# A change to a kernel

A Trainium2 kernel in raw Bass. Each change is traced through the code before it is run; then its result is given, and at the end why.

## The inputs

The reference program's inputs, by name, type and shape:

~~~text
x: float32 [16, 512, 256]
adj: int32 [16, 512, 512]
L0_gnn_Wq: float32 [256, 256]
L0_gnn_Wk: float32 [256, 256]
L0_gnn_Wv: float32 [256, 256]
L0_gnn_Wg: float32 [256, 512]
L0_gnn_bg: float32 [256]
L0_ffn_router_w: float32 [256, 8]
L0_ffn_Wg: float32 [8, 256, 512]
L0_ffn_Wu: float32 [8, 256, 512]
L0_ffn_Wd: float32 [8, 512, 256]
L0_ffn_Sg: float32 [256, 512]
L0_ffn_Su: float32 [256, 512]
L0_ffn_Sd: float32 [512, 256]
~~~

## The kernel

This version passes the check below. Parts that the changes do not touch are left out, as marked.

~~~python
from contextlib import ExitStack
import concourse.bass as bass
from concourse import mybir
P = 128
F32 = mybir.dt.float32
F32R = mybir.dt.float32r
BF16 = mybir.dt.bfloat16
I32 = mybir.dt.int32
U32 = mybir.dt.uint32
ALU = mybir.AluOpType
ACT = mybir.ActivationFunctionType
AX_X = mybir.AxisListType.X
LN_EPS = 1e-5
MASKED = -1e30
BLOCK = 512
XW = 256 + 4
UNIT_AT = {"R0": 2, "G0": 3, "G1": 5, "C0": 8, "C1": 9, "P0": 10, "P1": 11, "Z0": 12, "Z1": 13,
           "Q0": 14, "K0": 15, "V0": 17, "Q1": 18, "K1": 20, "V1": 21, "M0": 22, "M1": 23,
           "X0": 24, "X1": 25, "L0": 27, "T0": 29}
ACT_AT = {"tanh": 16, "exp": 2}
DVE_AT = {"mark": 0, "weigh": 2, "place": 3, "stat": 4, "var": 5, "norm1": 6, "xn0": 7, "xn1": 8, "bias0": 11,
          "bias1": 14, "gate": 17, "x1": 18, "stat2": 19, "var2": 20, "xn2": 22, "norm0": 24, "choose": 31}
POOL_AT = {"rstd": 5, "scatter": 6, "diff": 13, "x1": 14, "rstd2": 20}
HIGH_ON_DVE = {0, 8, 16, 24}
def attention_phase(nc, sems, x, adj, wqkv, wgate, bg, router_w, xn_dram, x1_dram, xt2_dram, xg_dram,
                    ident, msum, xn2, idx, s_scat, region):
    NB, N, D = x.shape
    NT = N // P
    NH = 8
    DK = D // NH
    KF = D // P
    HPT = P // DK
    SCALE = float(DK) ** -0.5
    E = router_w.shape[1]
    AHEAD = 2
    LAG = 3
    POS = NH * NT
    VW = 2 * DK + 2
    ctx = ExitStack()
    with ctx:
        def sb(name, shape, dt=F32):
            return ctx.enter_context(nc.sbuf_tensor(name, shape, dt))
        def sem(name):
            return sems.enter_context(nc.semaphore(name))
        banks = [ctx.enter_context(nc.psum_tensor(f"bank{i}", [P, 512], F32)) for i in range(8)]
        S = banks[0:2]
        T = banks[2:4]
        C = banks[4]
        BT = banks[5]
        G = banks[6:8]
# ... lines 51 to 59 left out
        QH, QL, KH, KL = range(4)
        qk = sb("qk", [P, KF, 4, N], F32R)
        stack = sb("stack", [P, NH, 2, N], F32R)
        SR = 3 * DK
# ... lines 64 to 156 left out
        RT_MAX = NT
        RT_IX = RT_MAX + NT
        RT_EF = RT_IX + 1
        RT_OH = RT_EF + 1
        RT_MB = RT_OH + 1
        RT_DL = RT_MB + 1
        RT_MSD = RT_DL + 1
        RT_EA = RT_MSD + 1
        RT_W0 = RT_EA + 1
        RT_W1 = RT_W0 + 3
        RT_MS = RT_W1 + 1
        RT_PICK = RT_MS + 1
        RT_SLOT = RT_PICK + 1
        RT_IDX = RT_SLOT + 1
        RT = RT_IDX
# ... lines 172 to 176 left out
        UNITS = {p: name for name, p in sorted(UNIT_AT.items(), key=lambda x: x[1])}
        ORDER = list(UNITS.values())
        NU = len(ORDER)
        HI = [u for u in ORDER if u[0] in "PQKVC"]
# ... lines 181 to 183 left out
        def late(b):
            return b >= 2 if isinstance(b, int) else True
        def unit(b, name):
            return (b + 1) * NU + ORDER.index(name)
        def bank(par, name):
            return G[(par * NU + ORDER.index(name)) % 2]
        def hi_index(b, name):
            return (b + 1) * len(HI) + HI.index(name)
# ... lines 192 to 201 left out
        def ahead(b, h, att, pre):
            return (b, h + AHEAD, att) if h + AHEAD < NH else (b + 1, h + AHEAD - NH, pre)
        def behind(b, p, lag, att):
            if p >= lag:
                return b, p - lag, att
            before = att if not isinstance(b, int) else 0 < b <= NB
            return b - 1, p - lag + POS, before
        def f32(t):
            return t.bitcast(F32)
        @block.sync
        def _(sp):
# ... lines 213 to 219 left out
            def body(b, par, att, pre, post):
                B = b + 1
                A = b - 1
                if pre:
                    if not isinstance(B, int) or B > 0:
                        sp.wait_ge(g_full, unit(b - 1, "P1") + 1)
                        sp.wait_ge(s_xnst, B * 16)
                    sp.dma_start(xn[:, :, :], x_t[bass.ds(B, 1)].rearrange("o p i d -> p (o i) d")
                                 if not isinstance(B, int) else x_t[B]).then_inc(s_x, 16)
                    sp.wait_ge(s_bias, B * 2)
                    sp.dma_start(adj_i[:, :, :], (adj_t[B] if isinstance(B, int) else
                                 adj_t[bass.ds(B, 1)].rearrange("o p i n -> p (o i) n"))[:, 0:2]).then_inc(s_adj, 16)
                if post:
                    sp.wait_ge(s_d, A * 2)
                    sp.wait_ge(s_xnst, A * 16 + 16)
                    dyn = not isinstance(A, int)
                    sp.dma_start(xp[:, :, :], x_t[bass.ds(A, 1)].rearrange("o p i d -> p (o i) d")
                                 if dyn else x_t[A]).then_inc(s_xp, 16)
                    sp.dma_start(xnp[:, :, :], xn_t[bass.ds(A, 1)].rearrange("o p i d -> p (o i) d")
                                 if dyn else xn_t[A]).then_inc(s_xp, 16)
                for h in range(NH):
                    if h == 2 and pre:
                        sp.wait_ge(s_xn, B * NT + NT)
                        sp.dma_start(xn_t[B] if isinstance(B, int) else
                                     xn_t[bass.ds(B, 1)].rearrange("o p i d -> p (o i) d"),
                                     xn[:, :, :]).then_inc(s_xnst, 16)
                    if h == 3 and pre:
                        sp.wait_ge(s_bias, B * 2 + 1)
                        sp.dma_start(adj_i[:, :, :], (adj_t[B] if isinstance(B, int) else
                                     adj_t[bass.ds(B, 1)].rearrange("o p i n -> p (o i) n"))[:, 2:4]).then_inc(s_adj, 16)
                    gb, gh, there = ahead(b, h, att, pre)
                    if there:
                        sp.wait_ge(s_done, (gb * NH + gh) * (NT + 1) + NT + 1)
                        sp.dma_start(f32(stack[SR:SR + 2, gh, 0, :]).rearrange("t (i c) -> t i c", c=P),
                                     f32(row[:, gh % 4, :])).then_inc(s_row[gh], 16)
                    for r in {4: [0, 1], 5: [2, 3], 6: [4, 5], 7: [6, 7]}.get(h, []):
                        if not pre:
                            continue
                        if att:
                            sp.wait_ge(t_full, b * POS + r * NT + NT)
                            sp.nop().then_inc(s_held_sp, 1)
                        m, j = r // HPT, r % HPT
                        sp.wait_ge(g_free, unit(b, "K0" if m == 0 else "K1") + 1)
                        for rows, (a, c) in enumerate([(QH, KH), (QL, KH), (QH, KL)]):
                            sp.dma_start(f32(stack[DK * rows:DK * rows + DK, r, :, :]),
                                         f32(qk[DK * j:DK * j + DK, m, a:c + 1:c - a, :])).then_inc(s_ref[r], 16)
                    dyn = not isinstance(A, int)
                    if h == 6 and post:
                        sp.wait_ge(s_mix, A * 2 + 2)
                        sp.dma_start(x1_t[bass.ds(A, 1)].rearrange("o p i d -> p (o i) d")
                                     if dyn else x1_t[A], x1[:, :, :]).then_inc(s_st, 16)
                    if h == 7 and post:
                        sp.wait_ge(g_free, unit(b, "X1") + 1)
                        sp.dma_start(xt2_dram[bass.ds(A, 1)].rearrange("o p c -> p (o c)")
                                     if dyn else xt2_dram[A],
                                     z[:, :, :].rearrange("p i d -> p (i d)")).then_inc(s_st, 16)
# ... lines 276 to 278 left out
        def _(pe):
# ... lines 280 to 289 left out
            def do_unit(b, par, name):
                B, A = b + 1, b - 1
# ... lines 292 to 423 left out
        def _(act):
# ... lines 425 to 430 left out
            def evacuate(b, par, name):
                B, A = b + 1, b - 1
# ... lines 433 to 471 left out
            def body(b, par, att, pre, post):
                A = b - 1
                for h in range(NH):
                    for t in range(NT):
                        p = h * NT + t
                        if p - 1 in UNITS:
                            name = UNITS[p - 1]
                            if name[0] in "ZGR":
                                pass
                            elif has(b, name, att, pre, post):
                                evacuate(b, par, name)
                            else:
                                act.wait_ge(g_full, unit(b, name) + 1)
                                if name in HI:
                                    act.wait_ge(g_hi, hi_index(b, name))
                                else:
                                    act.wait_ge(g_free, unit(b, name))
                                act.nop().then_inc(g_hi if name in HI else g_free, 1)
                        if att:
                            n = b * POS + p
                            act.wait_ge(t_full, n + 1)
                            if not isinstance(b, int) or b > 0 or p >= 4:
                                act.wait_ge(p_lo, n - 3)
                            act.activation(pf[p % 4][:, :], T[p % 2][:, :], ACT.Exp, scale=SCALE).then_inc(p_exp, 1)
                        eb, ep, was = behind(b, p, 1, att)
                        if was and ep not in HIGH_ON_DVE:
                            n = eb * POS + ep
                            act.wait_ge(p_exp, n + 1)
                            act.wait_ge(p_hi, n)
                            if not isinstance(eb, int) or eb > 0 or ep >= 4:
                                act.wait_ge(pv, n - 3)
                            act.activation(ph[ep % 4][:, :], pf[ep % 4][:, :], ACT.Copy).then_inc(p_hi, 1)
                        if p == ACT_AT["tanh"] and post:
                            act.wait_ge(g_free, unit(b, "Z1") + 1)
                            act.activation(z[:, :, :], z[:, :, :], ACT.Tanh, scale=0.5).then_inc(s_z, 1)
                        if p == ACT_AT["exp"] and late(b):
                            second_choice(b - 2)
                        eb, ep, was = behind(b, p, NT + LAG - 1, att)
                        if was and t == (NT + LAG - 1) % NT:
                            eh = ep // NT
                            act.wait_ge(pv, eb * POS + eh * NT + NT)
                            if not (isinstance(eb, int) and eb == 0 and eh < 2):
                                act.wait_ge(b_full, eb * NH + eh - 1)
                            act.activation(ct[eh % 2][0:2 * DK + 1, :], C[0:2 * DK + 1, :], ACT.Copy).then_inc(s_ct, 1)
                        eb, ep, was = behind(b, p, 2 * NT + 1, att)
                        if was and t == 1:
                            eh = ep // NT
                            act.wait_ge(b_full, eb * NH + eh + 1)
                            if eh % 4 == 0:
                                act.wait_ge(s_norm, eb * 6)
                            act.activation(cb[:, eh, :, 0:2 * DK + 1],
                                           BT[:, 0:NT * VW].rearrange("p (i w) -> p i w", w=VW)[:, :, 0:2 * DK + 1],
                                           ACT.Copy).then_inc(b_free, 1)
# ... lines 525 to 527 left out
        def _(dve):
# ... lines 529 to 547 left out
            def low(b, par, name):
                B, A = b + 1, b - 1
# ... lines 550 to 582 left out
            def skip(b, name):
# ... lines 584 to 588 left out
                dve.nop().then_inc(g_free, 1)
            def statistics(src, st, s, base):
                dve.wait_ge(s, base)
                for i in range(NT):
                    dve.bn_stats(st[:, i, :], src[:, i, :]).then_inc(s, 1)
            def variance(st, m, va, s, base):
                dve.wait_ge(s, base + NT)
                dve.nop().then_inc(s_held_dve, 1)
                for i in range(NT):
                    dve.bn_aggr(m[:, i, :], st[:, i, :]).then_inc(s, 1)
                dve.wait_ge(s, base + 2 * NT)
                dve.tensor_scalar(va[:, :], m[:, :, 1], LN_EPS, None, ALU.add).then_inc(s, 1)
            def normalise(half, b):
                hs = slice(4 * half, 4 * half + 4)
                base = b * 6 + 3 * half
                dve.wait_ge(b_free, b * NH + 4 * half + 4)
                dve.wait_ge(s_norm, base)
                dve.reciprocal(rden[:, hs, :], cb[:, hs, :, 2 * DK]).then_inc(s_norm, 1)
                cv = c_tok[:, :, :].rearrange("p i (h d) -> p h i d", d=DK)[:, hs]
                dve.tensor_tensor(cv, cb[:, hs, :, 0:DK], cb[:, hs, :, DK:2 * DK], ALU.add).then_inc(s_norm, 1)
                dve.wait_ge(s_norm, base + 2)
                dve.tensor_tensor(cv, cv, rden[:, hs, :].rearrange("p h (i o) -> p h i o", o=1)
                                  .to_broadcast([P, 4, NT, DK]), ALU.mult).then_inc(s_norm, 1)
# ... lines 612 to 666 left out
            def body(b, par, att, pre, post):
                B, A = b + 1, b - 1
# ... lines 669 to 780 left out
        def _(pool):
            for m in (ident, ident_b):
                pool.memset(m[:, :], 0.0).then_inc(s_const, 1)
            pool.memset(below[:, :], 1.0).then_inc(s_const, 1)
            pool.memset(ones_b[:, :], 1.0).then_inc(s_const, 1)
            pool.memset(mhalf[:, :], -0.5).then_inc(s_half, 1)
            pool.wait_ge(s_const, 4)
            for m in (ident, ident_b):
                pool.affine_select(out=m[:, :], in_=m[:, :], compare_op=ALU.not_equal, fill=1.0, base=0,
                                   pattern=[[-1, P]], channel_multiplier=1).then_inc(s_const, 1)
            pool.affine_select(out=below[:, :], in_=below[:, :], compare_op=ALU.is_gt, fill=0.0, base=0,
                               pattern=[[1, P]], channel_multiplier=-1).then_inc(s_const, 1)
            pool.iota(iota_i[:, :], [[1, E]], base=0, channel_multiplier=0).then_inc(s_const, 1)
            pool.iota(tok_i[:, :], [[P, NT]], base=0, channel_multiplier=1).then_inc(s_const, 1)
            pool.wait_ge(s_half, 1)
            def scatter(A, j):
                if j == 0:
                    pool.wait_ge(s_rt, A * RT + RT_IDX)
                    pool.nop().then_inc(s_held_pool, 1)
                i, k = j // 2, j % 2
                pool.indirect_dma_start(
                    out=xg_dram, out_offset=bass.IndirectOffsetOnAxis(ap=idx[:, i, k:k + 1], axis=0),
                    in_=xn2[:, i, :], in_offset=None).then_inc(s_scat, 16)
            def body(b, par, att, pre, post):
                B, A = b + 1, b - 1
                for p in range(POS):
                    if (b >= 2 if isinstance(b, int) else True) and 0 <= p - POOL_AT["scatter"] < 2 * NT:
                        scatter(b - 2, p - POOL_AT["scatter"])
                    if pre and p == POOL_AT["rstd"]:
                        pool.wait_ge(s_stat, B * (2 * NT + 1) + 2 * NT + 1)
                        pool.wait_ge(s_xn, B * NT)
                        pool.tensor_tensor(rstd[:, :], vr[:, :], mhalf[:, :], ALU.pow).then_inc(s_rstd, 1)
                    if post and p in (POOL_AT["diff"], POOL_AT["x1"]):
                        pool.wait_ge(s_norm, A * 6 + 6)
                        pool.wait_ge(s_xp, A * 32 + 32)
                        if p == POOL_AT["diff"]:
                            pool.wait_ge(g_free, (b) * NU)
                            pool.tensor_tensor(diff[:, :, :], xnp[:, :, :], c_tok[:, :, :], ALU.subtract).then_inc(s_d, 1)
                        else:
                            pool.wait_ge(s_st, A * 32)
                            pool.wait_ge(s_xn2, A * NT)
                            pool.tensor_tensor(x1[:, :, :], xp[:, :, :], c_tok[:, :, :], ALU.add).then_inc(s_d, 1)
                    if post and p == POOL_AT["rstd2"]:
                        pool.wait_ge(s_stat2, A * (2 * NT + 1) + 2 * NT + 1)
                        pool.tensor_tensor(rstd2[:, :], vr2[:, :], mhalf[:, :], ALU.pow).then_inc(s_rstd2, 1)
                    if att:
                        n = b * POS + p
                        pool.wait_ge(p_hi, n + 1)
                        if not isinstance(b, int) or b > 0 or p >= 4:
                            pool.wait_ge(pv, n - 3)
                        pool.tensor_tensor(pl[p % 4][:, :], pf[p % 4][:, :], f32(ph[p % 4][:, :]),
                                           ALU.subtract).then_inc(p_lo, 1)
            iterations(pool, body)
def ffn_phase(nc, sems, w_dram, xt2_dram, x1_dram, xg_dram, out, ident, msum, xn2, idx, s_scat, nb, region,
              experts, inter):
    D = out.shape[1]
    TOKENS = nb * BLOCK
    KF = D // P
    MT = inter // P
    NT = BLOCK // P
    SH = nb
    NR = (2 * TOKENS + experts * (BLOCK - 1)) // BLOCK
    NBLK = SH + NR
    GU = 2 * KF * inter
    WC = GU + MT * D
    CH = WC // 3
    assert CH == KF * inter == MT * D
    assert SH % 2 == 0 and NR % 2 == 1
    MAXB = TOKENS // BLOCK
    W0, W1, WE, WT = D, D + 1, D + 2, D + 3
    UNUSED = experts * region
    ctx = ExitStack()
    with ctx:
        def sb(name, shape, dt=F32):
            return ctx.enter_context(nc.sbuf_tensor(name, shape, dt))
        def sem(name):
            return sems.enter_context(nc.semaphore(name))
        banks = [ctx.enter_context(nc.psum_tensor(f"fbank{i}", [P, 512], F32)) for i in range(8)]
        GB, UB, TB, OB = banks[0:2], banks[2:4], banks[4:6], banks[6:8]
        raw = [sb(f"raw{s}", [P, WC]) for s in range(2)]
        wh = [sb(f"wh{s}", [P, WC], F32R) for s in range(2)]
        wl = [sb(f"wl{s}", [P, WC], F32R) for s in range(2)]
        xb = [sb(f"xb{s}", [P, NT, XW]) for s in range(2)]
        x1b = [sb(f"x1b{s}", [P, NT, D]) for s in range(2)]
        xh = [sb(f"xh{s}", [P, KF, BLOCK], F32R) for s in range(2)]
        xl = [sb(f"xl{s}", [P, KF, BLOCK], F32R) for s in range(2)]
        sg = [sb(f"sg{s}", [P, BLOCK]) for s in range(2)]
        am = [sb(f"am{s}", [P, BLOCK]) for s in range(2)]
        ah = [sb(f"ah{s}", [P, MT, BLOCK], F32R) for s in range(2)]
        al = [sb(f"al{s}", [P, MT, BLOCK], F32R) for s in range(2)]
        yb = [sb(f"yb{s}", [P, NT, D]) for s in range(2)]
        fones = sb("fones", [P, P], BF16)
        pad = sb("pad", [P, NT, XW])
        padi = sb("padi", [P, NT], I32)
        cnt = sb("cnt", [P, experts])
        ki = sb("ki", [P, MAXB], I32)
        kf_ = sb("kf_", [P, MAXB])
        cmp = sb("cmp", [P, experts, MAXB])
        nblk = sb("nblk", [P, experts])
        ones_e = sb("ones_e", [P, experts])
        cum = sb("cum", [P, experts])
        base = sb("base", [P, experts])
        ei = sb("ei", [P, experts], I32)
        ef = sb("eft", [P, experts])
        est = sb("est", [P, experts])
        shift = sb("shift", [P, experts])
        ji = sb("ji", [P, NR], I32)
        jf = sb("jf", [P, NR])
        ge0 = sb("ge0", [P, NR, experts])
        ge1 = sb("ge1", [P, NR, experts])
        jr = sb("jr", [P, NR])
        rows = sb("rows", [P, NR, experts])
        tef = sb("tef", [P, NR])
        trf = sb("trf", [P, NR])
        tab_e = sb("tab_e", [P, NR], I32)
        tab_r = sb("tab_r", [P, NR], I32)
        toff = sb("toff", [P, experts, NT], I32)
        tofff = sb("tofff", [P, experts, NT])
        tstart = sb("tstart", [P, experts])
        tidx = sb("tidx", [P, experts, NT], U32)
        own = sb("own", [P, 1])
        wa = sb("wa", [P, NT])
        wb = sb("wb", [P, NT])
        wt = [sb(f"wt{s}", [P, NT]) for s in range(2)]
        ix = [sb(f"ix{s}", [P, NT], U32) for s in range(2)]
        s_k = sem("s_k")
        s_cnt = sem("s_cnt")
        s_tb = sem("s_tb")
        s_pad = sem("s_pad")
        s_tail = sem("s_tail")
        s_raws = [sem(f"s_raws{t}") for t in range(3)]
        s_raw = [sem(f"s_raw{s}") for s in range(2)]
        s_xb = [sem(f"s_xb{s}") for s in range(2)]
        s_x1b = [sem(f"s_x1b{s}") for s in range(2)]
        s_yb = [sem(f"s_yb{s}") for s in range(2)]
        s_acc = sem("s_acc")
        s_wh = sem("s_wh")
        s_wl = sem("s_wl")
        s_tk = sem("s_tk")
        x_full = sem("x_full")
        x_hi = sem("x_hi")
        x_lo = sem("x_lo")
        g_full = sem("g_fullb")
        u_full = sem("u_full")
        s_sg = sem("s_sg")
        s_am = sem("s_am")
        s_ah = sem("s_ah")
        s_al = sem("s_al")
        y_full = sem("y_full")
        s_y = [sem(f"s_y{j}") for j in range(2)]
        s_held_dve, s_held_pool, s_held_sp = (sem(f"f_held_{e}") for e in ("dve", "pool", "sp"))
        block = ctx.enter_context(nc.Block())
        TB_N = 14
        TK = 5
        SW = 1
        def blocks(eng, body):
            body(0, 0, True, None, True)
            body(1, 1, True, True, True)
            body(2, 0, True, True, True)
            with eng.Fori(1, (SH - 2) // 2) as i:
                body(i * 2 + 1, 1, True, True, True)
                body(i * 2 + 2, 0, True, True, True)
            body(SH - 1, 1, True, True, False)
            body(SH, 0, False, True, False)
            body(SH + 1, 1, False, False, False)
            with eng.Fori(SH // 2 + 1, (NBLK - 1) // 2) as i:
                body(i * 2, 0, False, False, False)
                body(i * 2 + 1, 1, False, False, False)
            body(NBLK - 1, 0, False, False, None)
        def flat(s):
            return xb[s][:, :, :].rearrange("p i w -> p (i w)")[:, 0:KF * BLOCK]
        def parts(n, shared):
            return 0 if shared else (n - SH) * 3 + 3
        def wslot(s, shared):
            return SW if shared else s
        @block.gpsimd
        def _(pool):
            pool.memset(fones[:, :], 1.0).then_inc(s_k, 1)
            def low(s, part, before):
                pool.wait_ge(s_wh, before + part + 1)
                c = slice(CH * part, CH * part + CH)
                pool.tensor_tensor(wl[s][:, c], raw[s][:, c], f32(wh[s][:, c]), ALU.subtract).then_inc(s_wl, 1)
            for part in range(3):
                low(SW, part, 0)
            for j in range(2 * NT):
                pool.indirect_dma_start(
                    out=xg_dram, out_offset=bass.IndirectOffsetOnAxis(ap=idx[:, j // 2, j % 2:j % 2 + 1], axis=0),
                    in_=xn2[:, j // 2, :], in_offset=None).then_inc(s_scat, 16)
            pool.memset(pad[:, :, :], 0.0).then_inc(s_k, 1)
            pool.iota(ki[:, :], [[BLOCK, MAXB]], base=0, channel_multiplier=0).then_inc(s_k, 1)
            pool.iota(ei[:, :], [[1, experts]], base=0, channel_multiplier=0).then_inc(s_k, 1)
            pool.iota(ji[:, :], [[1, NR]], base=0, channel_multiplier=0).then_inc(s_k, 1)
            pool.iota(toff[:, :, :], [[0, experts], [P, NT]], base=0, channel_multiplier=1).then_inc(s_k, 1)
            pool.iota(padi[:, :], [[P, NT]], base=TOKENS, channel_multiplier=1).then_inc(s_k, 1)
            pool.wait_ge(s_tb, TB_N)
            for e in range(experts):
                for q in range(NT):
                    pool.indirect_dma_start(
                        out=xg_dram, out_offset=bass.IndirectOffsetOnAxis(ap=tidx[:, e, q:q + 1], axis=0),
                        in_=pad[:, q, :], in_offset=None).then_inc(s_tail, 16)
            def add(n, s, first):
                for j in range(2):
                    pool.wait_ge(s_y[j], n + 1)
                if first:
                    for t in range(2):
                        pool.wait_ge(s_yb[t], SH // 2 * 16)
                    pool.wait_ge(s_pad, 32)
                else:
                    pool.wait_ge(s_acc, (n - SH) * NT * 16)
                pool.nop().then_inc(s_held_pool, 1)
                for i in range(NT):
                    pool.indirect_dma_start(
                        out=out, out_offset=bass.IndirectOffsetOnAxis(ap=ix[s][:, i:i + 1], axis=0),
                        in_=yb[s][:, i, :], in_offset=None, compute_op=ALU.add).then_inc(s_acc, 16)
            def body(n, s, shared, before, after):
                if after is False:
                    for part in range(3):
                        low(1 - s, part, parts(n + 1, False))
                if before is False:
                    add(n - 1, 1 - s, isinstance(n, int) and n == SH + 1)
            blocks(pool, body)
            add(NBLK - 1, (NBLK - 1) % 2, False)
            pool.wait_ge(s_acc, NR * NT * 16)
        @block.sync
        def _(sp):
            def run_of(t, n):
                return (t[n * BLOCK:n * BLOCK + BLOCK] if isinstance(n, int) else
                        t[bass.ds(n * BLOCK, BLOCK)]).rearrange("(i p) d -> p i d", i=NT)
            def load_shared(n, s):
                sp.dma_start(flat(s), xt2_dram[n] if isinstance(n, int) else
                             xt2_dram[bass.ds(n, 1)].rearrange("o p c -> p (o c)")).then_inc(s_xb[s], 16)
            def load_x1(n, s):
                sp.dma_start(x1b[s][:, :, :], run_of(x1_dram, n)).then_inc(s_x1b[s], 16)
            def load_weights(n, s):
                r = n - SH
                e = sp.value_load(tab_e[0:1, r:r + 1] if isinstance(r, int) else tab_e[0:1, bass.ds(r, 1)],
                                  min_val=0, max_val=experts - 1)
                sp.dma_start(raw[s][:, :], w_dram[bass.ds(e, 1)].rearrange("o p c -> p (o c)")).then_inc(s_raw[s], 16)
            def load_routed(n, s):
                r = n - SH
                row = sp.value_load(tab_r[0:1, r:r + 1] if isinstance(r, int) else tab_r[0:1, bass.ds(r, 1)],
                                    min_val=0, max_val=UNUSED)
                sp.dma_start(xb[s][:, :, :], xg_dram[bass.ds(row, BLOCK)].rearrange("(p i) d -> p i d", i=NT)
                             ).then_inc(s_xb[s], 16)
            load_shared(0, 0)
            for part in range(3):
                c = slice(CH * part, CH * part + CH)
                sp.dma_start(raw[SW][:, c], w_dram[experts, :, c]).then_inc(s_raws[part], 16)
            load_shared(1, 1)
            load_x1(0, 0)
            load_x1(1, 1)
            def body(n, s, shared, before, after):
                if before is None:
                    return
                if after is False:
                    if isinstance(n, int) and n == SH - 1:
                        sp.wait_ge(s_tb, TB_N)
                    if isinstance(n, int) and n <= SH:
                        sp.wait_ge(s_wl, 3)
                    else:
                        sp.wait_ge(s_wl, parts(n - 1, False) + 3)
                    load_weights(n + 1, 1 - s)
                if after is not None:
                    if before:
                        sp.wait_ge(x_lo, n * KF)
                    else:
                        sp.wait_ge(x_full, (n - SH) * KF)
                    sp.nop().then_inc(s_held_sp, 1)
                    if after:
                        load_shared(n + 1, 1 - s)
                    else:
                        if isinstance(n, int) and n == SH - 1:
                            sp.wait_ge(s_scat, nb * 2 * NT * 16)
                            sp.wait_ge(s_tail, experts * NT * 16)
                            sp.wait_ge(s_pad, 32)
                        if not before:
                            sp.wait_ge(s_tk, (n - SH) * TK)
                            sp.nop().then_inc(s_held_sp, 1)
                        load_routed(n + 1, 1 - s)
                if isinstance(n, int) and n == 1:
                    sp.wait_ge(s_tb, TB_N)
                    sp.dma_start(out[TOKENS:TOKENS + BLOCK].rearrange("(q p) d -> p q d", p=P),
                                 pad[:, :, 0:D]).then_inc(s_pad, 16)
                    sp.dma_start(xg_dram[UNUSED:UNUSED + BLOCK].rearrange("(q p) d -> p q d", p=P),
                                 pad[:, :, :]).then_inc(s_pad, 16)
                if before:
                    for j in range(2):
                        sp.wait_ge(s_y[j], n)
                    sp.dma_start(run_of(out, n - 1), yb[1 - s][:, :, :]).then_inc(s_yb[1 - s], 16)
                    if after:
                        load_x1(n + 1, 1 - s)
            blocks(sp, body)
            for t in range(2):
                sp.wait_ge(s_yb[t], SH // 2 * 16)
        @block.tensor
        def _(pe):
            def turn(n, s):
                pe.wait_ge(s_xb[s], (n - s) * 8 + 16)
                for k in range(KF):
                    if not isinstance(n, int) or n > SH:
                        pe.wait_ge(x_lo, n * 2 + k - 1)
                    for i in range(NT):
                        last = pe.transpose(TB[k][:, P * i:P * i + P], xb[s][:, i, P * k:P * k + P], ident[:, :])
                    last.then_inc(x_full, 1)
            def split(out_, lh, ll, rh, rl, first, last):
                pe.matmul(out_, lh, rh, start=first, stop=False)
                pe.matmul(out_, lh, rl, start=False, stop=False)
                return pe.matmul(out_, ll, rh, start=False, stop=last)
            def gate_up(n, s, m, shared):
                ws = wslot(s, shared)
                if m == 0:
                    pe.wait_ge(x_lo, n * 2 + 2)
                k0 = n * MT + m
                for w, (bank, free, full) in enumerate([(GB, s_sg, g_full), (UB, s_am, u_full)]):
                    if m == 0:
                        pe.wait_ge(s_wl, parts(n, shared) + 1 + w)
                    if not (isinstance(k0, int) and k0 < 2):
                        pe.wait_ge(free, k0 - 1)
                    for k in range(KF):
                        c = CH * w + inter * k + P * m
                        last = split(bank[m % 2][:, :], wh[ws][:, c:c + P], wl[ws][:, c:c + P],
                                     xh[s][:, k, :], xl[s][:, k, :], k == 0, k == KF - 1)
                    last.then_inc(full, 1)
            def down(n, s, shared):
                ws = wslot(s, shared)
                pe.wait_ge(s_wl, parts(n, shared) + 3)
                pe.wait_ge(s_al, n * MT + MT)
                for j in range(2):
                    if isinstance(n, int) and n == 0:
                        pe.wait_ge(s_tb, 1)
                    else:
                        pe.wait_ge(s_y[j], n)
                    for ii in range(2):
                        i = 2 * j + ii
                        for m in range(MT):
                            c = 2 * CH + D * m
                            last = split(OB[j][:, D * ii:D * ii + D], ah[s][:, m, P * i:P * i + P],
                                         al[s][:, m, P * i:P * i + P], wh[ws][:, c:c + D], wl[ws][:, c:c + D],
                                         m == 0, m == MT - 1)
                    last.then_inc(y_full, 1)
            pe.wait_ge(s_k, 1)
            pe.matmul(OB[0][:, 0:experts], fones[:, :], msum[:, :], start=True, stop=True).then_inc(s_cnt, 1)
            def body(n, s, shared, before, after):
                gate_up(n, s, 0, shared)
                gate_up(n, s, 1, shared)
                if before is not None:
                    down(n - 1, 1 - s, before)
                gate_up(n, s, 2, shared)
                if after is False:
                    turn(n + 1, 1 - s)
                gate_up(n, s, 3, shared)
            blocks(pe, body)
            down(NBLK - 1, 0, False)
        @block.scalar
        def _(act):
            def high(n, s, shared):
                if shared:
                    act.wait_ge(s_xb[s], (n - s) * 8 + 16)
                    if not isinstance(n, int) or n >= 2:
                        act.wait_ge(u_full, (n - 1) * MT)
                for k in range(KF):
                    if not shared:
                        act.wait_ge(x_full, (n - SH) * 2 + k + 1)
                    act.activation(xh[s][:, k, :], flat(s)[:, BLOCK * k:BLOCK * k + BLOCK] if shared else TB[k][:, :],
                                   ACT.Copy).then_inc(x_hi, 1)
            def out_(n, s, first):
                act.wait_ge(s_tk, (n - SH) * TK + TK)
                if first:
                    act.wait_ge(s_yb[s], SH // 2 * 16)
                else:
                    act.wait_ge(s_acc, (n - 1 - SH) * NT * 16)
                for j in range(2):
                    act.wait_ge(y_full, n * 2 + j + 1)
                    for ii in range(2):
                        i = 2 * j + ii
                        last = act.activation(yb[s][:, i, :], OB[j][:, D * ii:D * ii + D], ACT.Copy,
                                              scale=wt[s][:, i:i + 1])
                    last.then_inc(s_y[j], 1)
            def silu(n, s, m):
                k0 = n * MT + m
                act.wait_ge(g_full, k0 + 1)
                if not (isinstance(k0, int) and k0 < 2):
                    act.wait_ge(s_am, k0 - 1)
                act.activation(sg[m % 2][:, :], GB[m % 2][:, :], ACT.Silu).then_inc(s_sg, 1)
                act.wait_ge(s_am, k0 + 1)
                act.activation(ah[s][:, m, :], am[m % 2][:, :], ACT.Copy).then_inc(s_ah, 1)
            high(0, 0, True)
            def body(n, s, shared, before, after):
                silu(n, s, 0)
                silu(n, s, 1)
                if before is False:
                    out_(n - 1, 1 - s, isinstance(n, int) and n <= SH + 2)
                silu(n, s, 2)
                if after is not None:
                    high(n + 1, 1 - s, after)
                silu(n, s, 3)
            blocks(act, body)
            out_(NBLK - 1, 0, False)
        @block.vector
        def _(dve):
            step = [0]
            def chain(ins):
                step[0] += 1
                ins.then_inc(s_tb, 1)
                dve.wait_ge(s_tb, step[0])
            def over(a, shape, pattern):
                return a.rearrange(pattern, o=1).to_broadcast(shape)
            def high(s, part):
                c = slice(CH * part, CH * part + CH)
                dve.tensor_copy(wh[s][:, c], raw[s][:, c]).then_inc(s_wh, 1)
            def high_routed(n, s, part):
                dve.wait_ge(s_raw[s], (n - SH - s) * 8 + 16)
                if not (isinstance(n, int) and n == SH):
                    if part < 2:
                        dve.wait_ge(u_full, (n - 1) * MT)
                    else:
                        dve.wait_ge(y_full, (n - 1) * 2)
                high(s, part)
            def low_x(n, s, shared):
                for k in range(KF):
                    dve.wait_ge(x_hi, n * 2 + k + 1)
                    dve.tensor_tensor(xl[s][:, k, :], flat(s)[:, BLOCK * k:BLOCK * k + BLOCK] if shared else
                                      TB[k][:, :], f32(xh[s][:, k, :]), ALU.subtract).then_inc(x_lo, 1)
            def mul(n, s, m):
                k0 = n * MT + m
                dve.wait_ge(u_full, k0 + 1)
                dve.wait_ge(s_sg, k0 + 1)
                if not (isinstance(k0, int) and k0 < 2):
                    dve.wait_ge(s_al, k0 - 1)
                dve.tensor_tensor(am[m % 2][:, :], sg[m % 2][:, :], UB[m % 2][:, :], ALU.mult).then_inc(s_am, 1)
                dve.wait_ge(s_ah, k0 + 1)
                dve.tensor_tensor(al[s][:, m, :], am[m % 2][:, :], f32(ah[s][:, m, :]), ALU.subtract).then_inc(s_al, 1)
            def out_shared(n, s):
                dve.wait_ge(s_x1b[s], (n - s) * 8 + 16)
                if not isinstance(n, int) or n >= 2:
                    dve.wait_ge(s_yb[s], (n - s) * 8)
                for j in range(2):
                    dve.wait_ge(y_full, n * 2 + j + 1)
                    dve.tensor_tensor(yb[s][:, 2 * j:2 * j + 2, :], OB[j][:, :].rearrange("p (i d) -> p i d", d=D),
                                      x1b[s][:, 2 * j:2 * j + 2, :], ALU.add).then_inc(s_y[j], 1)
            def take(n, s):
                r = n - SH
                t0 = r * TK
                dve.wait_ge(s_xb[s], (n - s) * 8 + 16)
                if not (isinstance(n, int) and n < SH + 2):
                    dve.wait_ge(s_acc, (r - 1) * NT * 16)
                if not (isinstance(n, int) and n == SH):
                    dve.wait_ge(s_tk, t0)
                dve.nop().then_inc(s_held_dve, 1)
                dve.tensor_copy(own[:, :], tef[:, r:r + 1] if isinstance(r, int) else tef[:, bass.ds(r, 1)]
                                ).then_inc(s_tk, 1)
                dve.tensor_copy(ix[s][:, :], xb[s][:, :, WT]).then_inc(s_tk, 1)
                dve.wait_ge(s_tk, t0 + 2)
                dve.scalar_tensor_tensor(out=wa[:, :], in0=xb[s][:, :, WE], scalar=own[:, 0:1], in1=xb[s][:, :, W0],
                                         op0=ALU.is_equal, op1=ALU.mult).then_inc(s_tk, 1)
                dve.scalar_tensor_tensor(out=wb[:, :], in0=xb[s][:, :, WE], scalar=own[:, 0:1], in1=xb[s][:, :, W1],
                                         op0=ALU.not_equal, op1=ALU.mult).then_inc(s_tk, 1)
                dve.wait_ge(s_tk, t0 + 4)
                dve.tensor_tensor(wt[s][:, :], wa[:, :], wb[:, :], ALU.add).then_inc(s_tk, 1)
            def tables():
                dve.wait_ge(s_k, 7)
                dve.tensor_copy(kf_[:, :], ki[:, :]).then_inc(s_k, 1)
                dve.tensor_copy(ef[:, :], ei[:, :]).then_inc(s_k, 1)
                dve.tensor_copy(jf[:, :], ji[:, :]).then_inc(s_k, 1)
                dve.tensor_copy(tofff[:, :, :], toff[:, :, :]).then_inc(s_k, 1)
                dve.tensor_copy(pad[:, :, WT], padi[:, :]).then_inc(s_k, 1)
                dve.memset(ones_e[:, :], 1.0).then_inc(s_k, 1)
                dve.wait_ge(s_k, 13)
                dve.tensor_scalar(est[:, :], ef[:, :], float(region), None, ALU.mult).then_inc(s_k, 1)
                dve.tensor_scalar(jr[:, :], jf[:, :], float(BLOCK), None, ALU.mult).then_inc(s_k, 1)
                dve.wait_ge(s_k, 15)
                dve.wait_ge(s_cnt, 1)
                chain(dve.tensor_copy(cnt[:, :], OB[0][:, 0:experts]))
                chain(dve.tensor_tensor(cmp[:, :, :], over(cnt[:, :], [P, experts, MAXB], "p (e o) -> p e o"),
                                        over(kf_[:, :], [P, experts, MAXB], "p (o k) -> p o k"), ALU.is_gt))
                chain(dve.tensor_reduce(nblk[:, :], cmp[:, :, :], AX_X, ALU.add))
                chain(dve.tensor_tensor_scan(cum[:, :], ones_e[:, :], nblk[:, :], 0.0, ALU.mult, ALU.add))
                chain(dve.tensor_tensor(base[:, :], cum[:, :], nblk[:, :], ALU.subtract))
                chain(dve.scalar_tensor_tensor(out=shift[:, :], in0=base[:, :], scalar=float(BLOCK), in1=est[:, :],
                                               op0=ALU.mult, op1=ALU.subtract))
                jb = over(jf[:, :], [P, NR, experts], "p (j o) -> p j o")
                dve.tensor_tensor(ge0[:, :, :], jb, over(base[:, :], [P, NR, experts], "p (o e) -> p o e"),
                                  ALU.is_ge).then_inc(s_k, 1)
                chain(dve.tensor_tensor(ge1[:, :, :], jb, over(cum[:, :], [P, NR, experts], "p (o e) -> p o e"),
                                        ALU.is_ge))
                dve.wait_ge(s_k, 16)
                chain(dve.tensor_tensor(ge0[:, :, :], ge0[:, :, :], ge1[:, :, :], ALU.subtract))
                chain(dve.tensor_tensor(rows[:, :, :], over(jr[:, :], [P, NR, experts], "p (j o) -> p j o"),
                                        over(shift[:, :], [P, NR, experts], "p (o e) -> p o e"), ALU.subtract))
                dve.tensor_tensor(tstart[:, :], cnt[:, :], est[:, :], ALU.add).then_inc(s_k, 1)
                dve.tensor_scalar(trf[:, :], ge1[:, :, experts - 1], float(UNUSED), None, ALU.mult).then_inc(s_k, 1)
                chain(dve.tensor_tensor(rows[:, :, :], rows[:, :, :], ge0[:, :, :], ALU.mult))
                dve.tensor_tensor(ge1[:, :, :], ge0[:, :, :], over(ef[:, :], [P, NR, experts], "p (o e) -> p o e"),
                                  ALU.mult).then_inc(s_k, 1)
                dve.wait_ge(s_k, 19)
                dve.tensor_tensor(tofff[:, :, :], tofff[:, :, :],
                                  over(tstart[:, :], [P, experts, NT], "p (e o) -> p e o"), ALU.add).then_inc(s_k, 1)
                dve.tensor_reduce(tef[:, :], ge1[:, :, :], AX_X, ALU.add).then_inc(s_k, 1)
                chain(dve.tensor_reduce(jr[:, :], rows[:, :, :], AX_X, ALU.add))
                dve.wait_ge(s_k, 21)
                chain(dve.tensor_tensor(trf[:, :], trf[:, :], jr[:, :], ALU.add))
                chain(dve.tensor_copy(tab_r[:, :], trf[:, :]))
                dve.tensor_copy(tidx[:, :, :], tofff[:, :, :]).then_inc(s_k, 1)
                dve.wait_ge(s_k, 22)
                chain(dve.tensor_copy(tab_e[:, :], tef[:, :]))
                assert step[0] == TB_N, step
            def body(n, s, shared, before, after):
                if before:
                    pass
                if after is False:
                    high_routed(n + 1, 1 - s, 0)
                    high_routed(n + 1, 1 - s, 1)
                mul(n, s, 0)
                if isinstance(n, int) and n == 0:
                    tables()
                mul(n, s, 1)
                if after is False:
                    high_routed(n + 1, 1 - s, 2)
                if before:
                    out_shared(n - 1, 1 - s)
                mul(n, s, 2)
                if after is not None:
                    low_x(n + 1, 1 - s, after)
                if not shared:
                    take(n, s)
                mul(n, s, 3)
            for part in range(3):
                dve.wait_ge(s_raws[part], 16)
                high(SW, part)
                if part == 1:
                    low_x(0, 0, True)
            blocks(dve, body)
def f32(t):
    return t.bitcast(F32)
def program(nc, x, adj, wqkv, wgate, bg, router_w, w_all, out):
    nb, n, d = x.shape
    experts = router_w.shape[1]
    inter = w_all.shape[2] * P // (3 * d)
    tokens = nb * n
    region = tokens + BLOCK
    assert XW == d + 4 and n == BLOCK
    xn_dram = nc.dram_tensor("xn_dram", (tokens, d), F32, kind="Internal").ap()
    x1_dram = nc.dram_tensor("x1_dram", (tokens, d), F32, kind="Internal").ap()
    xt2_dram = nc.dram_tensor("xt2_dram", (nb, P, n * d // P), F32, kind="Internal").ap()
    xg_dram = nc.dram_tensor("xg_dram", (experts * region + BLOCK, XW), F32, kind="Internal").ap()
    with ExitStack() as ctx:
        def sb(name, shape, dt=F32):
            return ctx.enter_context(nc.sbuf_tensor(name, shape, dt))
        ident = sb("ident", [P, P])
        msum = sb("msum", [P, experts], BF16)
        xn2 = sb("xn2", [P, n // P, XW])
        idx = sb("idx", [P, n // P, 2], U32)
        s_scat = ctx.enter_context(nc.semaphore("s_scat"))
        attention_phase(nc, ctx, x, adj, wqkv, wgate, bg, router_w, xn_dram, x1_dram, xt2_dram, xg_dram,
                        ident, msum, xn2, idx, s_scat, region)
        ffn_phase(nc, ctx, w_all, xt2_dram, x1_dram, xg_dram, out, ident, msum, xn2, idx, s_scat, nb, region,
                  experts, inter)
def kernel(x, adj, L0_gnn_Wq, L0_gnn_Wk, L0_gnn_Wv, L0_gnn_Wg, L0_gnn_bg, L0_ffn_router_w,
           L0_ffn_Wg, L0_ffn_Wu, L0_ffn_Wd, L0_ffn_Sg, L0_ffn_Su, L0_ffn_Sd):
    import numpy as np
    import concourse.bacc as bacc
    from concourse.bass_utils import run_bass_kernel_spmd
    def rows(w):
        w = np.asarray(w)
        e, k, n = w.shape
        return w.reshape(e, k // P, P, n).transpose(0, 2, 1, 3).reshape(e, P, k // P * n)
    arrays = {
        "x": np.asarray(x),
        "adj": np.asarray(adj),
        "wqkv": np.concatenate([np.asarray(w).T for w in (L0_gnn_Wq, L0_gnn_Wk, L0_gnn_Wv)], axis=1),
        "wgate": np.asarray(L0_gnn_Wg).T,
        "bg": np.asarray(L0_gnn_bg),
        "router_w": np.asarray(L0_ffn_router_w),
        "w_all": np.concatenate([np.concatenate([rows(w), rows(np.asarray(s)[None])], axis=0) for w, s in (
            (L0_ffn_Wg, L0_ffn_Sg), (L0_ffn_Wu, L0_ffn_Su), (L0_ffn_Wd, L0_ffn_Sd))], axis=2),
    }
    nc = bacc.Bacc("TRN2", target_bir_lowering=False, num_devices=1)
    in_map, args = {}, []
    for name, a in arrays.items():
        a = np.ascontiguousarray(a)
        in_map[f"in_{name}"] = a
        args.append(nc.dram_tensor(f"in_{name}", a.shape, mybir.dt.from_np(a.dtype), kind="ExternalInput").ap())
    nb, n, d = arrays["x"].shape
    out = nc.dram_tensor("out_x", (nb * n + BLOCK, d), F32, kind="ExternalOutput").ap()
# ... lines 1365 to 1368 left out
~~~

## The check

Each version is built for the chip and then run in the instruction-level simulator with its race detector on. The run must end, and the outputs must be finite and agree with the reference within bounds. A version can fail by a data race, a semaphore race, a deadlock, NaN or inf, wrong values, a read of memory that it has not written, or a refusal by the build. The simulator fills memory that was never written with NaN and refuses most reads of bytes that still belong to an earlier tile.

## Change 1, to the kernel above

~~~diff
--- before.py
+++ after.py
@@ -956,6 +956,11 @@
         @block.gpsimd
         def _(pool):
             pool.memset(fones[:, :], 1.0).then_inc(s_k, 1)
+            pool.iota(ki[:, :], [[BLOCK, MAXB]], base=0, channel_multiplier=0).then_inc(s_k, 1)
+            pool.iota(ei[:, :], [[1, experts]], base=0, channel_multiplier=0).then_inc(s_k, 1)
+            pool.iota(ji[:, :], [[1, NR]], base=0, channel_multiplier=0).then_inc(s_k, 1)
+            pool.iota(toff[:, :, :], [[0, experts], [P, NT]], base=0, channel_multiplier=1).then_inc(s_k, 1)
+            pool.iota(padi[:, :], [[P, NT]], base=TOKENS, channel_multiplier=1).then_inc(s_k, 1)
             def low(s, part, before):
                 pool.wait_ge(s_wh, before + part + 1)
                 c = slice(CH * part, CH * part + CH)
@@ -966,12 +971,6 @@
                 pool.indirect_dma_start(
                     out=xg_dram, out_offset=bass.IndirectOffsetOnAxis(ap=idx[:, j // 2, j % 2:j % 2 + 1], axis=0),
                     in_=xn2[:, j // 2, :], in_offset=None).then_inc(s_scat, 16)
-            pool.memset(pad[:, :, :], 0.0).then_inc(s_k, 1)
-            pool.iota(ki[:, :], [[BLOCK, MAXB]], base=0, channel_multiplier=0).then_inc(s_k, 1)
-            pool.iota(ei[:, :], [[1, experts]], base=0, channel_multiplier=0).then_inc(s_k, 1)
-            pool.iota(ji[:, :], [[1, NR]], base=0, channel_multiplier=0).then_inc(s_k, 1)
-            pool.iota(toff[:, :, :], [[0, experts], [P, NT]], base=0, channel_multiplier=1).then_inc(s_k, 1)
-            pool.iota(padi[:, :], [[P, NT]], base=TOKENS, channel_multiplier=1).then_inc(s_k, 1)
             pool.wait_ge(s_tb, TB_N)
             for e in range(experts):
                 for q in range(NT):
@@ -1237,7 +1236,8 @@
                                          op0=ALU.not_equal, op1=ALU.mult).then_inc(s_tk, 1)
                 dve.wait_ge(s_tk, t0 + 4)
                 dve.tensor_tensor(wt[s][:, :], wa[:, :], wb[:, :], ALU.add).then_inc(s_tk, 1)
-            def tables():
+            def count_blocks():
+                dve.memset(pad[:, :, :], 0.0).then_inc(s_k, 1)
                 dve.wait_ge(s_k, 7)
                 dve.tensor_copy(kf_[:, :], ki[:, :]).then_inc(s_k, 1)
                 dve.tensor_copy(ef[:, :], ei[:, :]).then_inc(s_k, 1)
@@ -1258,6 +1258,7 @@
                 chain(dve.tensor_tensor(base[:, :], cum[:, :], nblk[:, :], ALU.subtract))
                 chain(dve.scalar_tensor_tensor(out=shift[:, :], in0=base[:, :], scalar=float(BLOCK), in1=est[:, :],
                                                op0=ALU.mult, op1=ALU.subtract))
+            def locate_blocks():
                 jb = over(jf[:, :], [P, NR, experts], "p (j o) -> p j o")
                 dve.tensor_tensor(ge0[:, :, :], jb, over(base[:, :], [P, NR, experts], "p (o e) -> p o e"),
                                   ALU.is_ge).then_inc(s_k, 1)
@@ -1267,6 +1268,7 @@
                 chain(dve.tensor_tensor(ge0[:, :, :], ge0[:, :, :], ge1[:, :, :], ALU.subtract))
                 chain(dve.tensor_tensor(rows[:, :, :], over(jr[:, :], [P, NR, experts], "p (j o) -> p j o"),
                                         over(shift[:, :], [P, NR, experts], "p (o e) -> p o e"), ALU.subtract))
+            def tables():
                 dve.tensor_tensor(tstart[:, :], cnt[:, :], est[:, :], ALU.add).then_inc(s_k, 1)
                 dve.tensor_scalar(trf[:, :], ge1[:, :, experts - 1], float(UNUSED), None, ALU.mult).then_inc(s_k, 1)
                 chain(dve.tensor_tensor(rows[:, :, :], rows[:, :, :], ge0[:, :, :], ALU.mult))
@@ -1285,15 +1287,15 @@
                 chain(dve.tensor_copy(tab_e[:, :], tef[:, :]))
                 assert step[0] == TB_N, step
             def body(n, s, shared, before, after):
-                if before:
-                    pass
                 if after is False:
                     high_routed(n + 1, 1 - s, 0)
                     high_routed(n + 1, 1 - s, 1)
                 mul(n, s, 0)
+                mul(n, s, 1)
                 if isinstance(n, int) and n == 0:
+                    locate_blocks()
+                if isinstance(n, int) and n == 1:
                     tables()
-                mul(n, s, 1)
                 if after is False:
                     high_routed(n + 1, 1 - s, 2)
                 if before:
@@ -1304,6 +1306,7 @@
                 if not shared:
                     take(n, s)
                 mul(n, s, 3)
+            count_blocks()
             for part in range(3):
                 dve.wait_ge(s_raws[part], 16)
                 high(SW, part)
~~~

### Trace

1. The diff, in order.
- Hunk 1 (`pool`): five `iota`s (`ki`, `ei`, `ji`, `toff`, `padi`), each adding 1 to `s_k`, move up behind the `fones` memset.
- Hunk 2: the same iotas and `pool.memset(pad...)` leave their place after the scatters.
- Hunk 3: `tables` starts as `count_blocks`, with a new `dve.memset(pad[:, :, :], 0.0).then_inc(s_k, 1)`.
- Hunks 4 and 5: the middle becomes `locate_blocks`, and the tail stays `tables`.
- Hunk 6: `body` drops a `pass`; `locate_blocks` runs after `mul(0,·,1)`, and `tables` moves to n = 1.
- Hunk 7: `count_blocks()` runs before the `s_raws` loop.

2. Does `s_k` still total correctly? Pool gives 1 + 5 = 6, and the new vector memset makes 7, which is what `dve.wait_ge(s_k, 7)` needs. Six vector increments then give 13, two give 15, and `ge0` gives 16. In `tables`, `tstart`, `trf` and `ge1` give 17 to 19, `tofff` and `tef` give 20 and 21, and `tidx` gives 22. Every threshold equals the whole sum of increments issued so far, so the vector waits are sound.

3. Does `s_tb` still total 14? The chains are `cnt`, `cmp`, `nblk`, `cum`, `base`, `shift` (6); `ge1`, `ge0`, `rows` (9); `rows`, `jr`, `trf`, `tab_r`, `tab_e` (14). The order is unchanged, and the assert on `step[0] == TB_N` holds.

4. Are the moved operands in scope and written? `jb` is defined and used only inside `locate_blocks`. `tables` reads `ge0`, `ge1`, `rows`, `cnt`, `est`, `ef` and `tofff`, all written earlier on the vector engine behind waits. `kf_`, `ef`, `jf` and `tofff` are converted after `s_k` reaches 7, so the iotas have completed. The vector write of `pad[:, :, WT]` is behind the same wait, so the memset precedes it. Later readers of `pad` wait for `s_tb` 14, which follows the wait for 13. These close.

5. Can the new order deadlock? `count_blocks` waits for `s_k` 7, where pool's first six instructions have no wait between them, and for `s_cnt` 1, from the first PE matmul, which needs only `s_k` 1. Then the `s_raws` loop lets pool run `low`. At n = 1, `mul(1,·,0)` and `mul(1,·,1)` need `gate_up(1)`, hence `low_x(1)`, issued at n = 0. SP at n = 1 issues `load_shared(2)` before waiting for `s_tb` 14, and `tables` precedes `out_shared(0)`. `down(0)` waits for `s_tb` 1, which now comes early. No cycle appears.

6. Is `OB[0]` safe? The count matmul writes it, `cnt` copies it after `s_cnt` 1, and PE's `down(0)` writes it only after `pe.wait_ge(s_tb, 1)`. This closes.

7. Who else waits on `s_k`? PE does:
`pe.wait_ge(s_k, 1)`
`pe.matmul(OB[0][:, 0:experts], fones[:, :], msum[:, :], ...)`.
Before the change every early increment of `s_k` came from pool. The first was the `fones` memset, and the vector engine added its own only after seeing 7. Value 1 therefore stood for `fones`.

8. After the change two engines hold unguarded increments. Pool issues `memset(fones)` then +1. The vector engine issues `memset(pad)` then +1 as its first instruction in this block, with no wait in front. Does anything order the second behind the first? `dve.wait_ge(s_k, 7)` stands after the memset, not before it. The overview page of the Trainium skill says that engines run in parallel and synchronize only through semaphores, and none lies between these two.

9. Schedule by hand: the vector memset ends first, `s_k` is 0 + 1 = 1, PE passes, and the matmul loads `fones` while pool is still writing it. In the other order pool ends first and the wait means what was intended. `pad` has 4 · 260 = 1040 elements per partition against 128 for `fones`, so pool likely wins in time. That is only timing, and nothing enforces it. The same wait can be met by either increment, and the read of `fones` loses its ordering with it.

10. Do the moved iotas add a similar fault? They share pool's queue behind the `fones` memset. The GPSIMD page warns that its cores may start the next instruction early, but completion of an instruction needs all eight cores, and the vector wait for 7 needs all of them. Nothing further is found.

11. Ranking: the certain fault is that `s_k >= 1` on PE can be met by either of two unordered increments, on any schedule a happens-before detector examines. The unordered read of `fones` is its consequence and would be a data race under another report order. Values probably come out right in time order. The forecast is a semaphore race at PE's first wait.

Verdict before the run: it fails with a semaphore race (chance of passing: 5 in 100).

### Result

The version failed with a semaphore race.

~~~text
SemaphoreRace: PE (I-11430) waits for semaphore $159 s_k >= 1, which can be met by Pool (I-10822) (incremented it to 1) and also by Pool (I-10822) (incremented it to 1), Pool (I-10823) (incremented it to 2), Pool (I-10824) (incremented it to 4), Pool (I-10825) (incremented it to 5), Pool (I-10826) (incremented it to 6): on hardware the wait may pass after either.
~~~

## Trying a fix

Steps 7 to 9 found this fault: I-11430 is PE's `s_k >= 1`, and I-10822 is likely the `fones` memset. The listed Pool increments skip value 3, which fits the unguarded vector memset of `pad`. That increment has to follow I-10822's.

~~~diff
--- before.py
+++ after.py
@@ -1238,4 +1238,5 @@
                 dve.tensor_tensor(wt[s][:, :], wa[:, :], wb[:, :], ALU.add).then_inc(s_tk, 1)
             def count_blocks():
+                dve.wait_ge(s_k, 1)
                 dve.memset(pad[:, :, :], 0.0).then_inc(s_k, 1)
                 dve.wait_ge(s_k, 7)
~~~

Before the new wait only pool increments `s_k`, so value 1 means `fones` is written. The vector increment then comes after the one PE counts and cannot meet PE's wait in its place. Totals 7, 13 and 22 are unchanged, and pool's first memset has no wait before it in this block, so no cycle arises. The remaining risk is a fault in the moved tables that this message hid. Chance of passing: 90 in 100.

The patched version passed the check.

The run confirms, for the check only, that one vector wait suffices; the patched version was not run on a chip. The patch cures the fault, since the increment of the `pad` memset now follows the one for `fones`. It keeps every move of the change and the totals of `s_k`, and gives up only the overlap of the `pad` memset with the `fones` memset.

## Why change 1 failed

The rule, visible in the code and in line with the run, is that a threshold below the full count does not identify its producer while an unordered engine can also raise the semaphore. An increment that the wait did not count is safe when it is ordered after the wait, or after the increments that the wait counted; it races only when it is ordered after neither.

In the earlier kernel the first vector increment stood behind `dve.wait_ge(s_k, 7)`, and pool made all seven, `fones` first.

A chip could be harmed by the failing version: with no order between the two memsets, PE could read `fones` before it is written.

The trace in hindsight. The forecast was right. Steps 7 and 8 decided it, and both hold. The counts recompute: 6 + 1 = 7, then 13, 15, 16, 19, 21 and 22 on `s_k`, 14 chains on `s_tb`, and 4 · 260 = 1040 elements of `pad`. Step 9's guess that pool likely wins agrees with the message, where Pool made the value 1; the opposite order was not run. The pass of the patched version settles, for the check only, the doubts of steps 4 to 6 about the moved operands, deadlock and `OB[0]`, since the patch keeps those moves.

To carry over. When an increment of a shared semaphore moves to another engine, recheck every wait on it in every engine, above all a wait for less than the full count: with increments of 1, as here, a new increment that such a wait does not count must be ordered either after that wait or after the increments that it counts.
